# A change to a kernel

A Trainium2 kernel in raw Bass. Each change is traced through the code before it is run; then its result is given, and at the end why.

## The inputs

The reference program's inputs, by name, type and shape:

~~~text
x: float32 [32, 256, 128]
adj: float32 [32, 256, 256]
L0_gnn_w_se: float32 [3, 128]
L0_gnn_b_se: float32 [3]
L0_gnn_conv1_w: float32 [128, 128, 1]
L0_gnn_bn1_g: float32 [128]
L0_gnn_bn1_b: float32 [128]
L0_gnn_bn1_m: float32 [128]
L0_gnn_bn1_v: float32 [128]
L0_gnn_conv2_w: float32 [128, 128, 17]
L0_gnn_bn2_g: float32 [128]
L0_gnn_bn2_b: float32 [128]
L0_gnn_bn2_m: float32 [128]
L0_gnn_bn2_v: float32 [128]
L0_gnn_w_msg: float32 [128, 128]
L0_gnn_b_msg: float32 [128]
L0_gnn_w_ih: float32 [384, 256]
L0_gnn_b_ih: float32 [384]
L0_gnn_w_hh: float32 [384, 128]
L0_gnn_b_hh: float32 [384]
~~~

## The kernel

This version passes the check below. Parts that the changes do not touch are left out, as marked.

~~~python
from contextlib import ExitStack
import numpy as np
import concourse.bass as bass
from concourse import mybir
ALU = mybir.AluOpType
ACT = mybir.ActivationFunctionType
F32 = mybir.dt.float32
F32R = mybir.dt.float32r
P = 128
B = 32
N = 256
TAPS = 17
PAD = 8
EPS = 1e-5
GB = 8
NG = B // GB
C = GB * N
# ... lines 18 to 21 left out
CH = 512
NC = C // CH
MB = N // P
NB = CH // P
TG = TAPS // 4
# ... lines 27 to 32 left out
NSUM = 5
PRODUCTS = [
# ... lines 35 to 38 left out
NP = len(PRODUCTS)
G1, G2, B1, B2, M1, M2, V1, V2, BIR, BIZ, BHR, BHZ, BHN, BIN = range(14)
KAL, KCL, KAR, KCR, KNL, KNR, KNM = range(14, 21)
SEL, IDN = 21, 21 + P
NCST = 21 + 2 * P
ISD1, ISD2, SC1, SC2, SH1, SH2, TM1, TM2, BR, BZ, BH, BSE, BL, BRR, NSC2 = range(15)
# ... lines 45 to 51 stand in the diff
        def sb(name, shape, dt=F32):
            return ctx.enter_context(nc.sbuf_tensor(name, shape, dt))
        def sem(name):
            return ctx.enter_context(nc.semaphore(name))
        x = sb("x", [P, C])
        xs = sb("xs", [P, 2, CH])
        x_hi, x_lo = sb("x_hi", [P, C], F32R), sb("x_lo", [P, C], F32R)
        xn = sb("xn", [P, C // P, P])
        adj = sb("adj", [P, 2, 2, MB, N])
# ... lines 61 to 63 left out
        cw_hi = sb("cw_hi", [P, TAPS + NSUM * TG, P], F32R)
        cw_lo = sb("cw_lo", [P, TAPS + NSUM * TG, P], F32R)
        w_hi, w_lo = sb("w_hi", [P, NW, P], F32R), sb("w_lo", [P, NW, P], F32R)
        z_hi, z_lo = sb("z_hi", [P, ZW], F32R), sb("z_lo", [P, ZW], F32R)
        last_tap = sb("last_tap", [P, 1, P])
        cst = sb("cst", [P, NCST])
        vec = sb("vec", [P, NVEC])
        selb = sb("selb", [3, P])
        bse = sb("bse", [3, 1])
        bmsg = sb("bmsg", [2, P])
        bmsg_r = sb("bmsg_r", [2, P], F32R)
# ... lines 75 to 79 left out
        r, z, hn = sb("r", [P, 2, CH]), sb("z", [P, 2, CH]), sb("hn", [P, 2, CH])
        stats = sb("stats", [P, C // P, 6])
        mv = sb("mv", [P, C // P, 2])
        rstd = sb("rstd", [P, C // P])
        pconst = sb("pconst", [P, 4])
        A = r
        VL, VR = z, hn
# ... lines 87 to 100 stand in the diff
        x_first_loaded = [sem(f"x_first_loaded{s}") for s in range(2)]
        xs_loaded = [sem(f"xs_loaded{s}") for s in range(2)]
        xn_loaded = [sem(f"xn_loaded{k}") for k in range(NC)]
        adj_loaded = [sem(f"adj_loaded{s}") for s in range(2)]
        out_stored = [sem(f"out_stored{k}") for k in range(NC)]
        cst_loaded, bias_loaded, taps_loaded = sem("cst_loaded"), sem("bias_loaded"), sem("taps_loaded")
        small_loaded = [sem("small_loaded0"), sem("small_loaded1")]
        pconst_ready, eps_added, pool_step = sem("pconst_ready"), sem("eps_added"), sem("pool_step")
        vec_ready, bse_spread, setup_step = sem("vec_ready"), sem("bse_spread"), sem("setup_step")
        whi_ready, small_ready, gatesw_ready = sem("whi_ready"), sem("small_ready"), sem("gatesw_ready")
        tapsum_ready, cwhi_ready, cw_ready = sem("tapsum_ready"), sem("cwhi_ready"), sem("cw_ready")
        xhi_ready, x_ready = sem("xhi_ready"), sem("x_ready")
        conv1_done, h_ready = sem("conv1_done"), sem("h_ready")
        u_done, sq_ready, usum_done = sem("u_done"), sem("sq_ready"), sem("usum_done")
        lrhi_ready, lr_ready = sem("lrhi_ready"), sem("lr_ready")
# ... lines 116 to 118 left out
        d_ready, vahi_ready, va_ready = sem("d_ready"), sem("vahi_ready"), sem("va_ready")
# ... lines 120 to 124 left out
        gated_ready, narg_ready, diff_ready, f_ready = (
            sem("gated_ready"), sem("narg_ready"), sem("diff_ready"), sem("f_ready"))
# ... lines 127 to 144 left out
        def f32(ap):
            return ap.bitcast(F32)
        @block.sync
        def _(sp):
            def load_x(g, k):
                sp.dma_start(chunk(x, k), xt_d[g, :, k * CH:(k + 1) * CH]).then_inc(x_loaded[k], 16)
            def load_xs(g, k):
                sp.dma_start(xs[:, k % 2], xt_d[g, :, k * CH:(k + 1) * CH]).then_inc(xs_loaded[k % 2], 16)
            def load_xn(g, k):
                sp.dma_start(xn[:, NB * k:NB * k + NB, :],
                             xn_d[g, :, NB * k:NB * k + NB, :]).then_inc(xn_loaded[k], 16)
            def load_adj(g, pair):
                sp.dma_start(adj[:, pair % 2], adj_d[g, pair]).then_inc(adj_loaded[pair % 2], 16)
            def store(g, k):
                sp.wait_ge(out_ready, 4 * g + k + 1)
                sp.dma_start(out_d[g, :, NB * k:NB * k + NB, :],
                             xn[:, NB * k:NB * k + NB, :]).then_inc(out_stored[k], 16)
            def adj_rest(g):
# ... lines 163 to 169 stand in the diff
            sp.dma_start(bse[:, :], bse_d[:, :]).then_inc(bias_loaded, 16)
            sp.dma_start(selb[:, :], selb_d[:, :]).then_inc(bias_loaded, 16)
            sp.dma_start(bmsg[:, :], bmsg_d[:, :]).then_inc(bias_loaded, 16)
            for k in (2, 3):
                sp.dma_start(x_first[:, k - 2], xt_d[0, :, k * CH:(k + 1) * CH]).then_inc(x_first_loaded[k - 2], 16)
# ... lines 175 to 183 stand in the diff
                load_xn(0, k)
            adj_rest(0)
            with sp.Fori(0, NG - 1) as g:
                for s in range(2):
                    sp.wait_ge(x_ready, 4 * g + s + 3)
                    load_xs(g + 1, s)
                    sp.wait_ge(a_ready, 8 * g + 2 * s + 6)
                    load_adj(g + 1, s)
                for k in range(NC):
                    if k < 2:
                        sp.wait_ge(x_ready, 4 * g + k + 5)
                        load_xs(g + 1, k + 2)
                    sp.wait_ge(diff_ready, 4 * g + k + 1)
# ... lines 197 to 200 left out
                for k in range(NC):
                    sp.wait_ge(out_stored[k], 16 * g + 16)
# ... lines 203 to 205 left out
            for k in range(NC):
                sp.wait_ge(out_stored[k], 16 * NG)
        @block.tensor
        def _(pe):
            def mm(out, lhs, rhs, start=False, stop=False):
                return nc.tensor.matmul(out, lhs, rhs, start=start, stop=stop, skip_group_check=True)
            def three(out, w_h, w_l, v_h, v_l, start, stop):
                mm(out, w_h, v_h, start=start)
                mm(out, w_h, v_l)
                return mm(out, w_l, v_h, stop=stop)
            def conv1(g, k):
                pe.wait_ge(x_ready, 4 * g + k + 1)
                if k >= 2:
                    pe.wait_ge(h_ready, 4 * g + k - 1)
# ... lines 220 to 237 stand in the diff
                pe.wait_ge(x_ready, 4 * g + b // 2 + 1)
                rows = bmsg_r[:, :].rearrange("p (o d) -> p o d", o=1).broadcast_to([2, MB, P])
                mm(msg_bank[:, 0:MB * P], ones_r[:, :], rows, start=True)
                for mb in range(MB):
                    cols = msg_bank[:, mb * P:(mb + 1) * P]
                    mm(cols, nodes(x_hi, b, mb), w_hi[:, WMSG, :])
                    mm(cols, nodes(x_hi, b, mb), w_lo[:, WMSG, :])
                    last = mm(cols, nodes(x_lo, b, mb), w_hi[:, WMSG, :], stop=(mb == MB - 1))
                last.then_inc(msg_done, 1)
            def distances(g, b):
                q, i = b // 4, b % 4
# ... lines 249 to 254 stand in the diff
                              R[rows, q, :], start=True, stop=True)
                last.then_inc(dist_done, 1)
            def gather(g, b):
# ... lines 258 to 265 left out
                for mb in range(MB):
                    last = mm(nmp_bank[pair % 2][:, (b % 2) * N:(b % 2 + 1) * N], msg[:, b % 2, mb, :],
                              A[:, b % 2, mb * N:(mb + 1) * N], start=(mb == 0), stop=(mb == MB - 1))
                last.then_inc(nmp_done, 1)
            def conv2(g, n, first):
                slot, f, extra = PRODUCTS[n]
                if n == 0:
# ... lines 273 to 279 stand in the diff
                if n >= 2:
                    if (n - 2) % 3 == 0:
                        pe.wait_ge(s_ready, 3 * g + (n - 2) // 3 + 1)
                    else:
                        pe.wait_ge(prod_used, 6 * g + (n - 2) - (n - 2) // 3)
                for t in range(TG + extra):
                    w = 4 * t if t == TG else (4 * t + f if f < 4 else TAPS + TG * (f - 4) + t)
                    vh, vl = (V[:, slot, :].rearrange("p (b j) -> p b j", b=GB)[:, :, t:t + NI]
                              for V in (V_hi, V_lo))
                    last = three(conv2_bank[n % 2][:, :], cw_hi[:, w, :], cw_lo[:, w, :], vh, vl, t == 0,
                                 t == TG + extra - 1)
                last.then_inc(conv2_done, 1)
            def mix_stage(g, first):
                if not first:
                    pe.wait_ge(r_ready, 4 * g)
# ... lines 295 to 315 stand in the diff
                    return three(out[:, :], w_hi[:, w, :], w_lo[:, w, :], v[0], v[1], start, stop)
                if k >= 1:
                    pe.wait_ge(r_ready, 4 * g + k)
# ... lines 319 to 328 left out
                if k >= 1:
                    part(r_bank, ICR, ck, stop=True).then_inc(rhn_done, 1)
                    pe.wait_ge(narg_ready, 4 * g + k)
# ... lines 332 to 338 left out
            def turn(g, k):
                pe.wait_ge(f_ready, 4 * g + k + 1)
                if k >= 2:
                    pe.wait_ge(y_ready, 4 * g + k - 1)
                for j in range(NB):
                    last = nc.tensor.transpose(turn_bank[k % 2][:, j * P:(j + 1) * P],
                                               r[:, k % 2, j * P:(j + 1) * P], cst[:, IDN:IDN + P])
                last.then_inc(turn_done, 1)
            def gru_stage(g, last):
                for k in range(NC):
                    gates(g, k)
                    if k >= 1:
                        turn(g, k - 1)
                    if not last:
                        conv1(g + 1, k)
                if last:
                    turn(g, NC - 1)
            pe.wait_ge(bias_loaded, 48)
            mm(bank[2][:, 0:1], selb[:, :], bse[:, :], start=True, stop=True).then_inc(bse_spread, 1)
# ... lines 358 to 363 stand in the diff
                gru_stage(g, False)
                mix_stage(g + 1, False)
            gru_stage(NG - 1, True)
        @block.scalar
        def _(act):
            def v(c):
                return vec[:, c:c + 1]
            def split_x(g, k, first):
                if first and k >= 2:
                    act.wait_ge(x_first_loaded[k - 2], 16)
                    src = x_first[:, k - 2]
                else:
                    act.wait_ge(xs_loaded[k % 2], 32 * g + 16 * (k // 2) + (16 if first else 0))
                    src = xs[:, k % 2]
                if not first:
                    act.wait_ge(gx_done, 4 * g + k - 3)
                nc.scalar.activation(chunk(x_hi, k), src, ACT.Copy).then_inc(xhi_ready, 1)
            def relu1(g, k):
                act.wait_ge(conv1_done, 4 * g + k + 1)
# ... lines 383 to 394 stand in the diff
                    last = nc.scalar.activation(dst, u, ACT.Identity, bias=v(BRR), scale=cst[:, KAR:KAR + 1])
                last.then_inc(lrhi_ready, 1)
            def message(g, b):
                act.wait_ge(msg_done, 8 * g + b + 1)
                if b >= 2:
                    act.wait_ge(nmp_done, 8 * g + b - 1)
                nc.scalar.activation(msg[:, b % 2], msg_bank[:, 0:MB * P].rearrange("p (m d) -> p m d", m=MB),
                                     ACT.Relu).then_inc(msg_ready, 1)
            def weights(g, b):
                act.wait_ge(dist_done, 8 * g + b + 1)
                nc.scalar.activation(A[:, b % 2, :], dist_bank[b % 2][:, :], ACT.Exp).then_inc(exp_ready, 1)
            def sums_hi(g, pair):
                act.wait_ge(nmp_done, 8 * g + 2 * pair + 2)
                nc.scalar.activation(chunk(m_hi, pair), nmp_bank[pair % 2][:, :], ACT.Copy).then_inc(mhi_ready, 1)
            def early_hi(g, k):
                act.wait_ge(h_ready, 4 * g + k + 1)
                nc.scalar.activation(part(V_hi, H3, k), part(H, 3, k), ACT.Copy)
                act.wait_ge(d_ready, 4 * g + k + 1)
                nc.scalar.activation(V_hi[:, D2:D3 + 1, k * QS:(k + 1) * QS], EF[:, k % 2, 8:10, :],
                                     ACT.Copy).then_inc(vahi_ready, 1)
            def late_hi(g, k):
                act.wait_ge(ef_ready, 4 * g + k + 1)
                nc.scalar.activation(V_hi[:, F0:F3 + 1, k * QS:(k + 1) * QS], EF[:, k % 2, 4:8, :], ACT.Copy)
                nc.scalar.activation(V_hi[:, E1:E3 + 1, k * QS:(k + 1) * QS], odd_e(k), ACT.Copy).then_inc(vbhi_ready, 1)
            def shared(g, j):
                act.wait_ge(conv2_done, NP * g + 3 * j + 1)
                if j == 0:
                    act.wait_ge(vb_ready, 4 * g + 3)
                if j == 2:
                    act.wait_ge(prod_used, 6 * g + 2)
                nc.scalar.activation(S[:, j % 2, :], conv2_bank[(3 * j) % 2][:, :], ACT.Identity,
                                     bias=(v(SH2) if j == 0 else 0.0), scale=v(SC2)).then_inc(s_ready, 1)
# ... lines 427 to 456 stand in the diff
                    if not last:
                        split_x(g + 1, k, False)
                    act.wait_ge(rhn_done, 4 * g + k + 1)
                    nc.scalar.activation(r[:, k % 2, :], r_bank[:, :], ACT.Tanh, bias=v(BR), scale=0.5).then_inc(r_ready, 1)
                    nc.scalar.activation(hn[:, k % 2, :], hn_bank[:, :], ACT.Identity, bias=v(BH),
                                         scale=0.5).then_inc(hn_ready, 1)
                    if not last and k >= 1:
                        late_hi(g + 1, k - 1)
                    act.wait_ge(zin_done, 4 * g + k + 1)
                    nc.scalar.activation(z[:, k % 2, :], z_bank[:, :], ACT.Tanh, bias=v(BZ), scale=0.5).then_inc(z_ready, 1)
                    act.wait_ge(narg_ready, 4 * g + k + 1)
                    nc.scalar.activation(hn[:, k % 2, :], hn[:, k % 2, :], ACT.Tanh,
                                         bias=cst[:, BIN:BIN + 1]).then_inc(n_ready, 1)
                    if not last:
# ... lines 471 to 502 stand in the diff
            def rsqrt(dst, src, eps, n):
                shape = [P, dst.shape[1]]
                nc.gpsimd.tensor_tensor(dst, src, eps.broadcast_to(shape), ALU.add).then_inc(eps_added, 1)
                pool.wait_ge(eps_added, n)
                return nc.gpsimd.tensor_tensor(dst, dst, pconst[:, 2:3].broadcast_to(shape), ALU.pow)
# ... lines 508 to 510 left out
            def step(dst, a, b, op):
                nc.gpsimd.tensor_tensor(dst, a, b, op).then_inc(pool_step, 1)
                steps[0] += 1
                pool.wait_ge(pool_step, steps[0])
# ... lines 515 to 518 left out
            rsqrt(pair(vec, ISD1), pair(cst, V1), pconst[:, 0:1], 1).then_inc(eps_added, 1)
# ... lines 520 to 526 left out
            nc.gpsimd.tensor_tensor(vec[:, BH:BH + 1], cst[:, BHN:BHN + 1], half_c, ALU.mult).then_inc(vec_ready, 1)
# ... lines 528 to 533 left out
        def _(dve):
            steps = [0]
            def step(ins):
                steps[0] += 1
                ins.then_inc(setup_step, 1)
                dve.wait_ge(setup_step, steps[0])
            def v(c):
                return vec[:, c:c + 1]
            def con(c, n=P):
                return cst[0:n, c:c + 1]
            TT, TS, STT = nc.vector.tensor_tensor, nc.vector.tensor_scalar, nc.vector.scalar_tensor_tensor
            def setup_small():
                rows = H[:, :, :].rearrange("p c (b j) -> p (c b) j", b=GB)
                nc.vector.memset(rows[:, :, 0:JP], 0.0)
                nc.vector.memset(rows[:, :, JP + NI:J], 0.0)
# ... lines 549 to 572 stand in the diff
                for s, a, b in ((S01, 0, 1), (S23, 2, 3), (S02, 0, 2), (S13, 1, 3)):
                    last = TT(tapsum[s - 4], t[:, :, a, :], t[:, :, b, :], ALU.add)
                step(last)
# ... lines 576 to 582 stand in the diff
                dve.wait_ge(cwhi_ready, n)
                return TT(lo_sums[:, s], tapsum[s], f32(hi_sums[:, s]), ALU.subtract)
            def setup_taps_lo(a, b, n):
                dve.wait_ge(cwhi_ready, n)
                src = taps[:, a:b, :] if b < TAPS else last_tap[:, :, :]
                return TT(cw_lo[:, a:b, :], src, f32(cw_hi[:, a:b, :]), ALU.subtract)
            def split_x(g, k, first):
                dve.wait_ge(xhi_ready, 4 * g + k + 1)
                src = x_first[:, k - 2] if first and k >= 2 else xs[:, k % 2]
                TT(chunk(x_lo, k), src, f32(chunk(x_hi, k)), ALU.subtract).then_inc(x_ready, 1)
# ... lines 593 to 596 left out
            def early_differences(g, k):
                dve.wait_ge(h_ready, 4 * g + k + 1)
                TT(EF[:, k % 2, 8, :], part(H, 2, k), part(H, 3, k), ALU.subtract)
                TT(EF[:, k % 2, 9, :], part(H, 3, k), shifted(0, 1, k)[:, 0], ALU.subtract).then_inc(d_ready, 1)
            def early_lo(g, k):
                cols = slice(k * QS, (k + 1) * QS)
                dve.wait_ge(vahi_ready, 4 * g + k + 1)
                TT(part(V_lo, H3, k), part(H, 3, k), f32(part(V_hi, H3, k)), ALU.subtract)
                TT(V_lo[:, D2:D3 + 1, cols], EF[:, k % 2, 8:10, :], f32(V_hi[:, D2:D3 + 1, cols]),
                   ALU.subtract).then_inc(va_ready, 1)
            def late_differences_e(g, k):
                cols = slice(k * QS, (k + 1) * QS)
                TT(EF[:, k % 2, 0:2, :], H[:, 0:2, cols], H[:, 2:4, cols], ALU.subtract)
                TT(EF[:, k % 2, 2:4, :], H[:, 2:4, cols], shifted(0, 2, k), ALU.subtract).then_inc(e_ready, 1)
            def late_differences_f(g, k):
                dve.wait_ge(e_ready, 4 * g + k + 1)
                first_e = EF[:, k % 2, :, :].rearrange("p a b -> p (a b)")[:, 1:QS + 1]
                TT(EF[:, k % 2, 7, :], EF[:, k % 2, 3, :], first_e, ALU.subtract)
                TT(EF[:, k % 2, 4:7, :], EF[:, k % 2, 0:3, :], EF[:, k % 2, 1:4, :], ALU.subtract).then_inc(ef_ready, 1)
            def late_lo(g, k):
                cols = slice(k * QS, (k + 1) * QS)
                dve.wait_ge(vbhi_ready, 4 * g + k + 1)
                TT(V_lo[:, F0:F3 + 1, cols], EF[:, k % 2, 4:8, :], f32(V_hi[:, F0:F3 + 1, cols]), ALU.subtract)
                TT(V_lo[:, E1:E3 + 1, cols], odd_e(k), f32(V_hi[:, E1:E3 + 1, cols]),
                   ALU.subtract).then_inc(vb_ready, 1)
            def operands(g, q):
                dve.wait_ge(lrhi_ready, 2 * g + q + 1)
                STT(L[:, q, :], f32(L[:, q, :]), con(KNL), VL[:, q, 0:N], ALU.mult, ALU.add)
                STT(R[:, q, :], f32(R[:, q, :]), con(KNR), VR[:, q, 0:N], ALU.mult, ALU.add).then_inc(lr_ready, 1)
            def mask(g, b):
                if b % 2 == 0:
                    dve.wait_ge(adj_loaded[b // 2 % 2], 32 * g + 16 * (b // 4) + 16)
                dve.wait_ge(exp_ready, 8 * g + b + 1)
                TT(A[:, b % 2, :], A[:, b % 2, :], adj[:, b // 2 % 2, b % 2].rearrange("p m n -> p (m n)"),
                   ALU.mult).then_inc(a_ready, 1)
            def sums_lo(g, pair):
                dve.wait_ge(mhi_ready, 4 * g + pair + 1)
                TT(chunk(m_lo, pair), nmp_bank[pair % 2][:, :], f32(chunk(m_hi, pair)),
                   ALU.subtract).then_inc(m_ready, 1)
            def product(g, j, side):
                n = 3 * j + 1 + side
                dve.wait_ge(s_ready, 3 * g + j + 1)
                dve.wait_ge(conv2_done, NP * g + n + 1)
                if j == 0 and side == 0:
                    dve.wait_ge(vb_ready, 4 * g + 4)
                dst = grid(P1[:, side, :]) if j == 0 else inner(2 * (j - 1) + side)
                STT(dst, grid(conv2_bank[n % 2][:, :]), v(NSC2 if side else SC2), grid(S[:, j % 2, :]), ALU.mult,
                    ALU.add).then_inc(prod_used, 1)
            def conv_sum(g, c):
# ... lines 646 to 648 left out
                if c < 2:
                    TT(t, p1, t, ALU.add).then_inc(t_step, 1)
                    dve.wait_ge(t_step, 4 * g + 2 * c + 1)
                    TT(t, t, phase(x, c), ALU.add).then_inc(t_ready, 1)
                    TT(p1, p1, phase(x, c + 2), ALU.add).then_inc(t_step, 1)
                else:
                    dve.wait_ge(t_step, 4 * g + 2 * (c - 2) + 2)
                    TT(t, p1, t, ALU.subtract).then_inc(t_ready, 1)
            def conv_lo(g, c):
                dve.wait_ge(chi_ready, 4 * g + c + 1)
                STT(phase(c_lo, c), inner(c), 0.0, f32(phase(c_hi, c)), ALU.max, ALU.subtract).then_inc(c_ready, 1)
            def rows(k):
                return xn[:, NB * k:NB * k + NB, :]
            def residual(g, k):
                dve.wait_ge(turn_done, 4 * g + k + 1)
                dve.wait_ge(xn_loaded[k], 16 * g + 16)
                STT(rows(k), rows(k), 4.0, turn_bank[k % 2][:, :].rearrange("p (a d) -> p a d", a=NB), ALU.mult,
                    ALU.add).then_inc(y_ready, 1)
            def norm_stats(g, k):
                dve.wait_ge(y_ready, 4 * g + k + 1)
                for j in range(NB):
                    last = nc.vector.bn_stats(stats[:, NB * k + j, :], rows(k)[:, j, :])
                last.then_inc(stats_ready, 1)
            def norm_mean(k):
                for j in range(NB * k, NB * k + NB):
                    last = nc.vector.bn_aggr(mv[:, j, :], stats[:, j, :])
                last.then_inc(mv_ready, 1)
            def normalise(g, k):
                dve.wait_ge(rstd_ready, 4 * g + k + 1)
                for j in range(NB):
                    y, n = rows(k)[:, j, :], NB * k + j
                    last = TS(y, y, mv[:, n, 0:1], rstd[:, n:n + 1], ALU.subtract, ALU.mult)
                last.then_inc(out_ready, 1)
            def mix_stage(g, prev):
                def norm(what, *args):
                    if prev is not None:
# ... lines 685 to 758 stand in the diff
                    if not last and k >= 1:
                        late_lo(g + 1, k - 1)
                    dve.wait_ge(gated_ready, 4 * g + k + 1)
                    dve.wait_ge(zin_done, 4 * g + k + 1)
                    TT(hk, hk, in_bank[:, :], ALU.add).then_inc(narg_ready, 1)
# ... lines 764 to 766 left out
                    TT(rk, chunk(x, k), hk, ALU.subtract).then_inc(diff_ready, 1)
                    dve.wait_ge(diff_ready, 4 * g + k + 1)
                    dve.wait_ge(z_ready, 4 * g + k + 1)
                    STT(rk, zk, -1.0, rk, ALU.add, ALU.mult).then_inc(f_ready, 1)
                    if last and k >= 1:
                        norm_stats(g, k - 1)
                        dve.wait_ge(stats_ready, 4 * g + k)
                        norm_mean(k - 1)
                        if k < NC - 1:
                            normalise(g, k - 1)
                    if not last:
                        early_differences(g + 1, k)
# ... lines 779 to 784 stand in the diff
                    norm_stats(g, NC - 1)
                    dve.wait_ge(stats_ready, 4 * g + NC)
                    norm_mean(NC - 1)
# ... lines 788 to 809 stand in the diff
                mix_stage(g + 1, g)
            gru_stage(NG - 1, True)
def constants():
    con = np.zeros((P, 7), np.float32)
    sel = np.zeros((P, P), np.float32)
    selb = np.zeros((3, P), np.float32)
# ... lines 816 to 828 left out
    return con, sel, selb, np.eye(P, dtype=np.float32)
def kernel(**inputs):
# ... lines 831 to 833 left out
    x, adj = a["x"], a["adj"]
# ... lines 835 to 844 left out
    con, sel, selb, idn = constants()
# ... lines 846 to 864 left out
~~~

## The check

Each version is built for the chip and then run in the instruction-level simulator with its race detector on. The run must end, and the outputs must be finite and agree with the reference within bounds. A version can fail by a data race, a semaphore race, a deadlock, NaN or inf, wrong values, a read of memory that it has not written, or a refusal by the build. The simulator fills memory that was never written with NaN and refuses most reads of bytes that still belong to an earlier tile. The race detector takes semaphore waits and drains, with what follows from them, as order. Queue order serves between TensorE's matmuls and transposes, except in the row-tile case below; on another engine it does not order a compute instruction's write after an earlier compute instruction's read, whatever the distance. It also counts as data races, when nothing orders them, two engines on one PSUM bank and 32-partition quadrant, reads included; two matmuls from different row tiles of one tiling mode into one bank and quadrant; and two Pool instructions in which different Q7 cores both read or both write the same 16 partitions, the cores being counted from each operand's start partition. A wait on an engine's compute instruction covers its earlier compute instructions. Most reads of SBUF or PSUM bytes last written under another tensor's name are refused, padding included.

## Change 1, to the kernel above

~~~diff
--- before.py
+++ after.py
@@ -45,7 +45,8 @@
 NVEC = 15
 W1, WMSG, HHR, HHZ, HHN, ICR, ICZ, ICN, IMR, IMZ, IMN = range(11)
 NW = 11
-SM = 3 + 2 * P
+NF = 3
+SM = 3 + NF * P
 ZW = 224
 def build(nc, xt_d, xn_d, adj_d, wsm_d, wcv_d, cst_d, bmsg_d, bse_d, selb_d, out_d):
     with ExitStack() as ctx:
@@ -87,14 +88,15 @@
         ef = EF[:, :, :, :].rearrange("p u a b -> p (u a b)")
         S = ef[:, 0:2 * CH].rearrange("p (c n) -> p c n", c=2)
         P1 = ef[:, 2 * CH:4 * CH].rearrange("p (c n) -> p c n", c=2)
-        wraw = ef[:, 0:NW * P + 3]
+        w_first = hn[:, 1, 0:SM]
+        w_rest = adj[:, 1, :, :, :].rearrange("p b m n -> p (b m n)")[:, 0:(NW - NF) * P]
         taps = xn
         tapsum = [x[:, i * CH:(i + 1) * CH].rearrange("p (g o) -> p g o", g=TG) for i in range(4)]
         tapsum.append(z[:, 1, :].rearrange("p (g o) -> p g o", g=TG))
         x_first = r
         bank = [ctx.enter_context(nc.psum_tensor(f"bank{i}", [P, CH], F32)) for i in range(8)]
         conv1_bank = nmp_bank = [bank[0], bank[1]]
-        u_bank, dist_bank, msg_bank = bank[2], [bank[3], bank[4]], bank[5]
+        u_bank, dist_bank, msg_bank = [bank[2], bank[4]], [bank[3], bank[4]], bank[5]
         r_bank, z_bank, in_bank, hn_bank = bank[2], bank[3], bank[4], bank[5]
         conv2_bank = turn_bank = [bank[6], bank[7]]
         x_loaded = [sem(f"x_loaded{k}") for k in range(NC)]
@@ -163,7 +165,7 @@
                 for pair in range(2, 4):
                     sp.wait_ge(a_ready, 8 * g + 2 * pair - 2)
                     load_adj(g, pair)
-            sp.dma_start(wraw[:, 0:SM], wsm_d[:, 0:SM]).then_inc(small_loaded[0], 16)
+            sp.dma_start(w_first, wsm_d[:, 0:SM]).then_inc(small_loaded[0], 16)
             load_xs(0, 0)
             sp.dma_start(cst[:, :], cst_d[:, :]).then_inc(cst_loaded, 16)
             load_xs(0, 1)
@@ -175,9 +177,10 @@
             sp.dma_start(taps[:, :, :], wcv_d[:, 0:TAPS - 1, :]).then_inc(taps_loaded, 16)
             sp.dma_start(last_tap[:, :, :], wcv_d[:, TAPS - 1:TAPS, :]).then_inc(taps_loaded, 16)
             load_adj(0, 0)
-            sp.dma_start(wraw[:, SM:], wsm_d[:, SM:]).then_inc(small_loaded[1], 16)
+            sp.dma_start(w_rest, wsm_d[:, SM:]).then_inc(small_loaded[1], 16)
+            sp.wait_ge(gatesw_ready, 1)
             load_adj(0, 1)
-            sp.wait_ge(cw_ready, 4)
+            sp.wait_ge(cw_ready, 5)
             for k in range(NC):
                 load_x(0, k)
             for k in range(NC):
@@ -220,18 +223,16 @@
                 three(conv1_bank[k % 2][:, :], w_hi[:, W1, :], w_lo[:, W1, :], chunk(x_hi, k), chunk(x_lo, k),
                       True, True).then_inc(conv1_done, 1)
             def u_rows(g, q):
-                if q == 1:
-                    pe.wait_ge(lrhi_ready, 2 * g + 1)
                 pe.wait_ge(x_ready, 4 * g + 2 * q + 2)
                 for i in range(4):
                     b = 4 * q + i
                     s = slice(96 - 32 * i, ZW - 32 * i)
-                    last = three(u_bank[:, 0:N], z_hi[:, s], z_lo[:, s], x_hi[:, b * N:(b + 1) * N],
+                    last = three(u_bank[q][:, 0:N], z_hi[:, s], z_lo[:, s], x_hi[:, b * N:(b + 1) * N],
                                  x_lo[:, b * N:(b + 1) * N], i == 0, False)
                 last.then_inc(u_done, 1)
             def u_squares(g, q):
                 pe.wait_ge(sq_ready, 2 * g + q + 1)
-                mm(u_bank[:, 0:N], cst[:, SEL:SEL + P], VL[:, q, 0:N], stop=True).then_inc(usum_done, 1)
+                mm(u_bank[q][:, 0:N], cst[:, SEL:SEL + P], VL[:, q, 0:N], stop=True).then_inc(usum_done, 1)
             def messages(g, b):
                 if b >= 1:
                     pe.wait_ge(msg_ready, 8 * g + b)
@@ -249,6 +250,8 @@
                 pe.wait_ge(lr_ready, 2 * g + q + 1)
                 if b >= 2:
                     pe.wait_ge(exp_ready, 8 * g + b - 1)
+                elif b == 1:
+                    pe.wait_ge(lrhi_ready, 2 * g + 2)
                 rows = slice(32 * i, 32 * i + STACK)
                 for mb in range(MB):
                     last = mm(dist_bank[b % 2][:, mb * N:(mb + 1) * N], L[rows, q, mb * P:(mb + 1) * P],
@@ -273,7 +276,7 @@
                     pe.wait_ge(va_ready, 4 * g + 4)
                 if n == 3:
                     pe.wait_ge(vb_ready, 4 * g + 4)
-                if first and n < 4:
+                if first and n < 5:
                     pe.wait_ge(cw_ready, n + 1)
                 if not first and n < 2:
                     pe.wait_ge(y_ready, 4 * g + n - 1)
@@ -295,21 +298,21 @@
                     pe.wait_ge(hn_ready, 4 * g)
                 u_rows(g, 0)
                 messages(g, 0)
+                if not first:
+                    pe.wait_ge(narg_ready, 4 * g)
+                u_rows(g, 1)
                 u_squares(g, 0)
                 if not first:
                     turn(g - 1, NC - 1)
-                distances(g, 0)
+                u_squares(g, 1)
                 for n in range(NP):
                     conv2(g, n, first)
-                    if n == 0:
-                        u_rows(g, 1)
-                    if n == 1:
-                        u_squares(g, 1)
-                    if n + 1 < GB:
-                        messages(g, n + 1)
-                        distances(g, n + 1)
+                    if 1 <= n < GB:
+                        messages(g, n)
                     if n < GB:
-                        gather(g, n)
+                        distances(g, n)
+                    if n >= 1:
+                        gather(g, n - 1)
             def gates(g, k):
                 xk, mk, ck = ((chunk(a, k), chunk(b, k)) for a, b in ((x_hi, x_lo), (m_hi, m_lo), (c_hi, c_lo)))
                 def part(out, w, v, start=False, stop=False):
@@ -358,6 +361,7 @@
             pe.wait_ge(small_ready, 1)
             for k in range(NC):
                 conv1(0, k)
+            pe.wait_ge(small_ready, 2)
             mix_stage(0, True)
             pe.wait_ge(gatesw_ready, 1)
             with pe.Fori(0, NG - 1) as g:
@@ -383,12 +387,14 @@
                 src = conv1_bank[k % 2][:, :].rearrange("p (b c i) -> p b c i", b=2, c=PH)
                 dst = H[:, :, :].rearrange("p c (b j) -> p b c j", b=GB)[:, 2 * k:2 * k + 2, :, JP:JP + NI]
                 nc.scalar.activation(dst, src, ACT.Relu, bias=v(SH1), scale=v(SC1)).then_inc(h_ready, 1)
-            def squares(g, q):
+            def squares(g, q, first):
                 act.wait_ge(u_done, 2 * g + q + 1)
-                nc.scalar.activation(VL[:, q, 0:N], u_bank[:, 0:N], ACT.Square, bias=v(BSE)).then_inc(sq_ready, 1)
+                if first:
+                    act.wait_ge(small_ready, 3)
+                nc.scalar.activation(VL[:, q, 0:N], u_bank[q][:, 0:N], ACT.Square, bias=v(BSE)).then_inc(sq_ready, 1)
             def operands(g, q):
                 act.wait_ge(usum_done, 2 * g + q + 1)
-                u = u_bank[:, 0:N]
+                u = u_bank[q][:, 0:N]
                 for dst in (VL[:, q, 0:N], L[:, q, :]):
                     nc.scalar.activation(dst, u, ACT.Identity, bias=v(BL), scale=cst[:, KAL:KAL + 1])
                 for dst in (VR[:, q, 0:N], R[:, q, :]):
@@ -427,30 +433,35 @@
             def relu2(g, c):
                 act.wait_ge(t_ready, 4 * g + c + 1)
                 nc.scalar.activation(phase(c_hi, c), inner(c), ACT.Relu).then_inc(chi_ready, 1)
-            def mix_stage(g):
-                squares(g, 0)
+            def mix_head(g, first):
+                squares(g, 0, first)
                 message(g, 0)
+                if not first:
+                    act.wait_ge(f_ready, 4 * g)
+                squares(g, 1, first)
                 operands(g, 0)
-                weights(g, 0)
-                late_hi(g, 3)
-                for b in range(1, GB + 1):
-                    if b in (1, 4, 7):
-                        shared(g, b // 3)
-                    if b == 1:
-                        squares(g, 1)
-                    if b < GB:
-                        message(g, b)
-                        weights(g, b)
-                    if b == 2:
-                        operands(g, 1)
-                    if b in (3, 5, 7):
-                        sums_hi(g, b // 2 - 1)
-                    if b == 6:
-                        relu2(g, 0)
-                    if b == 7:
-                        relu2(g, 1)
-                relu2(g, 2)
-                sums_hi(g, 3)
+                operands(g, 1)
+            def mix_stage(g, first):
+                for n in range(NP):
+                    if n == 0 and first:
+                        weights(g, 0)
+                        taps_hi()
+                        late_hi(g, 2)
+                        shared(g, 0)
+                        late_hi(g, 3)
+                    elif n == 0:
+                        late_hi(g, 3)
+                        shared(g, 0)
+                        weights(g, 0)
+                    elif n % 3 == 0 and n < NP:
+                        shared(g, n // 3)
+                    if n in (5, 6, 8):
+                        relu2(g, {5: 0, 6: 1, 8: 2}[n])
+                    if 1 <= n < GB:
+                        message(g, n)
+                        weights(g, n)
+                    if n in (2, 4, 6, 8):
+                        sums_hi(g, n // 2 - 1)
                 relu2(g, 3)
             def gru_stage(g, last):
                 for k in range(NC):
@@ -471,32 +482,42 @@
                         relu1(g + 1, k)
                         early_hi(g + 1, k)
             act.wait_ge(small_loaded[0], 16)
-            nc.scalar.activation(w_hi[:, 0:2, :], wraw[:, 3:SM].rearrange("p (a b) -> p a b", b=P),
+            nc.scalar.activation(w_hi[:, 0:NF, :], w_first[:, 3:SM].rearrange("p (a b) -> p a b", b=P),
                                  ACT.Copy).then_inc(whi_ready, 1)
             for k in range(NC):
                 split_x(0, k, True)
             act.wait_ge(vec_ready, 1)
-            for k in range(NC):
+            sums = cw_hi[:, TAPS:, :].rearrange("p (s g) o -> p s g o", g=TG)
+            def sum_hi(s):
+                nc.scalar.activation(sums[:, s], tapsum[s], ACT.Copy).then_inc(cwhi_ready, 1)
+            def taps_hi():
+                nc.scalar.activation(cw_hi[:, 0:TAPS - 1, :], taps[:, :, :], ACT.Copy).then_inc(cwhi_ready, 1)
+            def gates_hi():
+                act.wait_ge(small_loaded[1], 16)
+                nc.scalar.activation(w_hi[:, NF:, :], w_rest.rearrange("p (a b) -> p a b", b=P),
+                                     ACT.Copy).then_inc(whi_ready, 1)
+            relu1(0, 0)
+            for k in range(1, NC):
                 relu1(0, k)
-            sums = cw_hi[:, TAPS:, :].rearrange("p (s g) o -> p s g o", g=TG)
+                early_hi(0, k - 1)
+            early_hi(0, NC - 1)
             act.wait_ge(taps_loaded, 32)
             nc.scalar.activation(cw_hi[:, TAPS - 1:TAPS, :], last_tap[:, :, :], ACT.Copy).then_inc(cwhi_ready, 1)
             act.wait_ge(tapsum_ready, 1)
-            nc.scalar.activation(sums[:, 4], tapsum[4], ACT.Copy).then_inc(cwhi_ready, 1)
-            act.wait_ge(small_loaded[1], 16)
-            nc.scalar.activation(w_hi[:, 2:, :], wraw[:, SM:].rearrange("p (a b) -> p a b", b=P),
-                                 ACT.Copy).then_inc(whi_ready, 1)
-            for k in range(NC):
-                early_hi(0, k)
-            for s in (1, 2, 0, 3):
-                nc.scalar.activation(sums[:, s], tapsum[s], ACT.Copy).then_inc(cwhi_ready, 1)
-            nc.scalar.activation(cw_hi[:, 0:TAPS - 1, :], taps[:, :, :], ACT.Copy).then_inc(cwhi_ready, 1)
-            for k in range(NC - 1):
-                late_hi(0, k)
-            mix_stage(0)
+            sum_hi(4)
+            sum_hi(1)
+            mix_head(0, True)
+            sum_hi(2)
+            late_hi(0, 0)
+            sum_hi(0)
+            late_hi(0, 1)
+            gates_hi()
+            sum_hi(3)
+            mix_stage(0, True)
             with act.Fori(0, NG - 1) as g:
                 gru_stage(g, False)
-                mix_stage(g + 1)
+                mix_head(g + 1, False)
+                mix_stage(g + 1, False)
             gru_stage(NG - 1, True)
         @block.gpsimd
         def _(pool):
@@ -549,24 +570,26 @@
                 nc.vector.memset(f32(z_hi[:, :]), 0.0)
                 nc.vector.memset(f32(ones_r[:, :]), 1.0)
                 step(nc.vector.memset(f32(z_lo[:, :]), 0.0))
-                dve.wait_ge(small_loaded[0], 16)
-                ws = wraw[:, 0:3].rearrange("p (o s) -> p o s", o=1).broadcast_to([P, 4, 3])
+                dve.wait_ge(whi_ready, 1)
+                TT(w_lo[:, 0:NF, :], w_first[:, 3:SM].rearrange("p (a b) -> p a b", b=P), f32(w_hi[:, 0:NF, :]),
+                   ALU.subtract).then_inc(small_ready, 1)
+            def setup_distance():
+                ws = w_first[:, 0:3].rearrange("p (o s) -> p o s", o=1).broadcast_to([P, 4, 3])
                 zh, zl = (t[:, 96:116].rearrange("p (q s) -> p q s", q=4)[:, :, 0:3] for t in (z_hi, z_lo))
-                step(nc.vector.tensor_copy(zh, ws))
+                nc.vector.tensor_copy(zh, ws)
+                dve.wait_ge(bias_loaded, 48)
+                step(nc.vector.tensor_copy(bmsg_r[:, :], bmsg[:, :]))
                 TT(zl, ws, f32(zh), ALU.subtract)
-                dve.wait_ge(bias_loaded, 48)
                 dve.wait_ge(cst_loaded, 16)
-                step(nc.vector.tensor_copy(bmsg_r[:, :], bmsg[:, :]))
-                STT(bmsg_r[:, :], f32(bmsg_r[:, :]), con(KNM, 2), bmsg[:, :], ALU.mult, ALU.add)
-                dve.wait_ge(whi_ready, 1)
-                TT(w_lo[:, 0:2, :], wraw[:, 3:SM].rearrange("p (a b) -> p a b", b=P), f32(w_hi[:, 0:2, :]),
-                   ALU.subtract).then_inc(small_ready, 1)
+                STT(bmsg_r[:, :], f32(bmsg_r[:, :]), con(KNM, 2), bmsg[:, :], ALU.mult,
+                    ALU.add).then_inc(small_ready, 1)
+            def setup_bias():
                 dve.wait_ge(bse_spread, 1)
                 step(nc.vector.tensor_copy(v(BSE), bank[2][:, 0:1]))
                 dve.wait_ge(vec_ready, 1)
                 STT(v(BL), v(BSE), con(KAL), con(KCL), ALU.mult, ALU.add)
-                step(STT(v(BRR), v(BSE), con(KAR), con(KCR), ALU.mult, ALU.add))
-                step(TS(v(NSC2), v(SC2), -1.0, None, ALU.mult))
+                STT(v(BRR), v(BSE), con(KAR), con(KCR), ALU.mult, ALU.add)
+                TS(v(NSC2), v(SC2), -1.0, None, ALU.mult).then_inc(small_ready, 1)
             def setup_sums():
                 dve.wait_ge(taps_loaded, 32)
                 t = taps[:, :, :].rearrange("p (g k) o -> p g k o", k=4)
@@ -576,7 +599,7 @@
                 TT(tapsum[4], tapsum[0], tapsum[3], ALU.add).then_inc(tapsum_ready, 1)
             def setup_gates_lo():
                 dve.wait_ge(whi_ready, 2)
-                TT(w_lo[:, 2:, :], wraw[:, SM:].rearrange("p (a b) -> p a b", b=P), f32(w_hi[:, 2:, :]),
+                TT(w_lo[:, NF:, :], w_rest.rearrange("p (a b) -> p a b", b=P), f32(w_hi[:, NF:, :]),
                    ALU.subtract).then_inc(gatesw_ready, 1)
             lo_sums, hi_sums = (c[:, TAPS:, :].rearrange("p (s g) o -> p s g o", g=TG) for c in (cw_lo, cw_hi))
             def setup_sum_lo(s, n):
@@ -685,74 +708,83 @@
                         what(*args)
                 def stats_done(k):
                     norm(lambda: dve.wait_ge(stats_ready, 4 * prev + k + 1))
+                first = prev is None
+                def late(k):
+                    late_differences_e(g, k)
+                    late_differences_f(g, k)
+                    late_lo(g, k)
                 norm(residual, prev, NC - 1)
-                operands(g, 0)
-                if prev is not None:
+                if first:
+                    operands(g, 0)
+                    operands(g, 1)
+                    setup_sum_lo(1, 3).then_inc(cw_ready, 1)
+                    late(0)
+                    setup_sum_lo(2, 4).then_inc(cw_ready, 1)
+                    late(1)
+                    setup_gates_lo()
+                else:
                     late_differences_e(g, 3)
                     late_differences_f(g, 3)
+                    norm_stats(prev, 0)
+                    operands(g, 0)
+                    operands(g, 1)
+                    late_lo(g, 3)
+                    stats_done(0)
                 mask(g, 0)
-                if prev is None:
-                    setup_sum_lo(1, 3).then_inc(cw_ready, 1)
-                    setup_sum_lo(2, 4).then_inc(cw_ready, 1)
-                    late_differences_e(g, 3)
-                    late_differences_f(g, 3)
-                else:
-                    late_lo(g, 3)
-                norm(norm_stats, prev, 0)
-                stats_done(0)
+                norm(norm_mean, 0)
+                if first:
+                    late(2)
+                    late(3)
+                norm(norm_stats, prev, 1)
+                product(g, 0, 0)
+                stats_done(1)
                 mask(g, 1)
-                norm(norm_mean, 0)
-                if prev is None:
-                    late_lo(g, 3)
-                    setup_sum_lo(0, 5)
+                norm(norm_mean, 1)
+                if first:
+                    setup_sum_lo(0, 5).then_inc(cw_ready, 1)
+                norm(normalise, prev, 0)
+                norm(norm_stats, prev, 2)
+                product(g, 0, 1)
+                stats_done(2)
+                mask(g, 2)
+                norm(norm_mean, 2)
+                if first:
                     setup_sum_lo(3, 6)
-                product(g, 0, 0)
-                norm(norm_stats, prev, 1)
-                stats_done(1)
-                mask(g, 2)
-                norm(norm_mean, 1)
-                operands(g, 1)
-                if prev is None:
                     setup_taps_lo(0, TAPS - 1, 7).then_inc(cw_ready, 1)
-                norm(normalise, prev, 0)
-                product(g, 0, 1)
-                norm(norm_stats, prev, 2)
-                stats_done(2)
-                mask(g, 3)
-                norm(norm_mean, 2)
                 sums_lo(g, 0)
                 norm(normalise, prev, 1)
                 norm(norm_stats, prev, 3)
                 stats_done(3)
-                mask(g, 4)
+                mask(g, 3)
                 norm(norm_mean, 3)
                 norm(normalise, prev, 2)
                 for k in range(NC):
                     dve.wait_ge(x_loaded[k], 16 * g + 16)
                 product(g, 1, 0)
-                mask(g, 5)
                 conv_sum(g, 0)
+                mask(g, 4)
                 sums_lo(g, 1)
                 norm(normalise, prev, 3)
                 product(g, 1, 1)
+                conv_sum(g, 1)
+                mask(g, 5)
+                conv_lo(g, 0)
                 mask(g, 6)
-                conv_sum(g, 1)
-                conv_lo(g, 0)
-                mask(g, 7)
                 sums_lo(g, 2)
                 conv_lo(g, 1)
                 product(g, 2, 0)
                 conv_sum(g, 2)
+                mask(g, 7)
                 conv_lo(g, 2)
-                sums_lo(g, 3)
                 product(g, 2, 1)
                 conv_sum(g, 3)
+                sums_lo(g, 3)
                 conv_lo(g, 3)
             def gru_stage(g, last):
                 for k in range(NC):
                     rk, zk, hk = r[:, k % 2, :], z[:, k % 2, :], hn[:, k % 2, :]
-                    if not last:
-                        split_x(g + 1, k, False)
+                    if not last and k == 0:
+                        split_x(g + 1, 0, False)
                     dve.wait_ge(r_ready, 4 * g + k + 1)
                     dve.wait_ge(hn_ready, 4 * g + k + 1)
                     STT(hk, rk, 1.0, hk, ALU.add, ALU.mult).then_inc(gated_ready, 1)
@@ -779,6 +811,7 @@
                         if k < NC - 1:
                             late_differences_e(g + 1, k)
                             late_differences_f(g + 1, k)
+                            split_x(g + 1, k + 1, False)
                         early_lo(g + 1, k)
                 if last:
                     residual(g, NC - 1)
@@ -788,22 +821,22 @@
                     normalise(g, NC - 2)
                     normalise(g, NC - 1)
             setup_small()
-            for k in range(NC):
-                split_x(0, k, True)
+            split_x(0, 0, True)
+            split_x(0, 1, True)
+            setup_distance()
+            split_x(0, 2, True)
+            split_x(0, 3, True)
+            early_differences(0, 0)
+            for k in range(1, NC):
+                if k >= 2:
+                    dve.wait_ge(va_ready, k - 1)
+                early_differences(0, k)
+                early_lo(0, k - 1)
+            early_lo(0, NC - 1)
+            setup_bias()
             setup_sums()
-            setup_gates_lo()
-            dve.wait_ge(gatesw_ready, 1)
-            for k in range(NC):
-                early_differences(0, k)
-                early_lo(0, k)
-                if k == 0:
-                    setup_taps_lo(TAPS - 1, TAPS, 1)
-                if k == 1:
-                    setup_sum_lo(4, 2).then_inc(cw_ready, 1)
-            for k in range(NC - 1):
-                late_differences_e(0, k)
-                late_differences_f(0, k)
-                late_lo(0, k)
+            setup_taps_lo(TAPS - 1, TAPS, 1)
+            setup_sum_lo(4, 2).then_inc(cw_ready, 1)
             mix_stage(0, None)
             with dve.Fori(0, NG - 1) as g:
                 gru_stage(g, False)
~~~

### Trace

1. The hunks in order.
- Constants: `NF = 3`, `SM = 3 + NF * P` = 387.
- Buffers: `w_first` is `hn[:, 1, 0:387]`, `w_rest` is adj slot 1. `u_bank` becomes `[bank[2], bank[4]]`.
- SP: the two small loads are redirected, a `gatesw_ready` wait comes before `load_adj(0, 1)`, and `cw_ready` 4 becomes 5.
- PE: `u_rows`/`u_squares` take a bank per q, `distances` gains `lrhi_ready`, conv2 waits `cw_ready` for n < 5, `mix_stage` is reordered, and a `small_ready` 2 wait is added.
- ACT: `squares` gains `small_ready` 3, `mix_head` is split off, and the prologue is reordered.
- DVE: `setup_small` is divided into `setup_small`, `setup_distance` and `setup_bias`. `mix_stage`, `gru_stage` and the prologue are reordered.

2. Shapes. `hn[:, 1]` has 512 columns, so 387 fit. `adj[:, 1]` holds 2*2*256 = 1024 and `w_rest` needs (11-3)*128 = 1024. Both aliases are views of the same named tensor, so no foreign-name read arises. No SBUF is added.

3. Does something overwrite `w_first` before its last read? ACT `operands(0, 1)` writes `VR[:, 1, 0:N]`, which is `hn[:, 1, 0:256]`. It follows `usum_done` 2, which PE gives after `pe.wait_ge(small_ready, 2)`. That count comes from the last instruction of `setup_distance`, after all reads of `ws` and of the three weight matrices. Closed.

4. Does adj slot 1 get its adjacency too early? SP has `sp.wait_ge(gatesw_ready, 1)`. `setup_gates_lo` gives it after `whi_ready` 2, so both readers of `w_rest` are done. `mask(0, 2)` then waits `adj_loaded[1]` 16. Closed.

5. Counts. `cwhi_ready`: last tap 1, sum4 2, sum1 3, sum2 4, sum0 5, sum3 6, taps 7. The DVE arguments are 1, 2, 3, 4, 5, 6, 7 for the same items. `cw_ready`: sum4 1, sum1 2, sum2 3, sum0 4, taps 5, as SP now expects. Which sum n = 3 uses stands in the left-out `PRODUCTS`, so that one stays undecided.

6. Progress in group 0. DVE `late(3)` waits `vbhi_ready` 4. ACT gives it after `shared(0, 0)`, which needs `conv2_done` 1 and `vb_ready` 3. PE reaches conv2(0) on `va_ready` 4 and `cw_ready` 1, both from the DVE prologue, and `vb_ready` 3 comes from `late(2)`. `squares(0, 0, True)` needs `small_ready` 3, which DVE gives after `early_lo(0, 3)`; its `vahi_ready` 4 comes from ACT before `mix_head`. No cycle is found here.

7. Later groups, bank 4. `u_rows(g, 1)` overwrites `in_bank`. Its last DVE reader gives `narg_ready` 4g, and PE waits for exactly that. `squares(g, 1)` writes `z[:, 1]`, last read by the f instruction of k = 3, and ACT waits `f_ready` 4g. The new `distances(g, 1)` wait, `lrhi_ready` 2g+2, covers ACT's reads of `u_bank[1]` before bank 4 is reused. These close.

8. Bank 2 in the prologue. PE writes `bank[2][:, 0:1]` and increments `bse_spread`. The reader is now in `setup_bias`: `step(nc.vector.tensor_copy(v(BSE), bank[2][:, 0:1]))`. The next writer is PE `u_rows(0, 0)`, into `u_bank[0]` = bank[2], columns 0:256, start at i = 0. Is the read before the write?
- PE order: `conv1(0, 0..3)`, which need `x_ready` up to 4 and `h_ready` up to 2, then `small_ready` 2, then `x_ready` 2, then `u_rows(0, 0)`.
- DVE order: splits 0 and 1, `setup_distance` (`small_ready` 2), splits 2 and 3 (`x_ready` 4), all early differences and early lows, and only then `setup_bias` (`small_ready` 3).

9. Every wait PE passes before `u_rows(0, 0)` is met by increments earlier than `setup_bias`: `x_ready` 4 and `small_ready` 2 come from earlier DVE instructions, and `h_ready` from ACT's relu1. `small_ready` 3 is waited for only by ACT, in `squares`, after `u_done`. So PE may write bank 2 while or before DVE reads it.

10. Did the old order cover this? There the copy stood in `setup_small`, before every `split_x`, so PE's `x_ready` waits covered it. The move drops that cover. The PSUM page of the Trainium skill says that a TensorE write and a VectorE read of one bank and quadrant at once raise a collision, and that a guard must be a semaphore. None orders this pair. DVE must moreover wait for `h_ready` 4 and `vahi_ready` 4 first, so PE is likely to have overwritten column 0 by then, and BSE would be taken from u data.

11. `z[:, 1]` in the prologue. `tapsum[4]` is `z[:, 1, :]`, read by DVE in `setup_sum_lo(4, 2)`. ACT `squares(0, 1, True)` writes `VL[:, 1, 0:N]`, the same bytes. ACT's waits are `u_done` 2 and `small_ready` 3, the latter given in `setup_bias`, before `setup_sums`. `tapsum_ready` covers only the sum's write. Formerly `u_rows(g, 1)` followed conv2(0), which waits `cw_ready` 1; now it precedes it. So this is a second unordered pair, a write after a read across engines.

12. Weighing. The two pairs found here lack any semaphore path: PE `u_rows(0, 0)` against the BSE copy on bank 2, and ACT `squares(0, 1)` against DVE `setup_sum_lo(4, 2)` on `z[:, 1]`. The missing order holds on every schedule, and the bank 2 pair is met first. Wrong values could follow, but the race detector should report the unordered access before that. No deadlock or build refusal shows in the printed lines. The forecast is a data race.

Verdict before the run: it fails with a data race (chance of passing: 3 in 100).

### Result

The version failed with a data race.

~~~text
PsumBankConflict: PSUM bank conflict (core 0): DVE READ(bank2) and the earlier PE WRITE(bank2) both use PSUM bank 2, partitions 0-31, and nothing orders them: the earlier instruction is PE instruction #25 and engine DVE is only synchronized with PE instructions through #13.
Prior Instruction I-255 :  PE Matmult out=[dt.float32@bank2_set:[[512, 128], [1, 256]]] in=[dt.float32r@x_hi_set+768:[[2048, 128], [1, 256]], dt.float32r@z_lo_set:[[224, 128], [1, 128]]] start_tensor_calc=False stop_tensor_calc=False tile_size=(128, 128) tile_position=(0, 0)  update:S[u_done]++1
Current Instruction I-1733 : DVE TensorCopy wait:S[bse_spread]>=1 out=[dt.float32@vec_set+11:[[15, 128], [1, 1]]] in=[dt.float32@bank2_set:[[512, 128], [1, 1]]]  update:S[setup_step]++1
~~~

## Trying a fix

Steps 8 to 10 found this fault: the DVE TensorCopy of BSE from bank2 has no order against the PE Matmult of `u_rows(0, 0)`; DVE knows PE only through #13, not #25. A repair must put the copy before `small_ready` 2. Step 11's pair on `z[:, 1]` needs `cw_ready` 1 before `squares(0, 1)`.

~~~diff
--- before.py
+++ after.py
@@ -439,4 +439,6 @@
                 if not first:
                     act.wait_ge(f_ready, 4 * g)
+                else:
+                    act.wait_ge(cw_ready, 1)
                 squares(g, 1, first)
                 operands(g, 0)
@@ -581,10 +583,10 @@
                 step(nc.vector.tensor_copy(bmsg_r[:, :], bmsg[:, :]))
                 TT(zl, ws, f32(zh), ALU.subtract)
+                dve.wait_ge(bse_spread, 1)
+                step(nc.vector.tensor_copy(v(BSE), bank[2][:, 0:1]))
                 dve.wait_ge(cst_loaded, 16)
                 STT(bmsg_r[:, :], f32(bmsg_r[:, :]), con(KNM, 2), bmsg[:, :], ALU.mult,
                     ALU.add).then_inc(small_ready, 1)
             def setup_bias():
-                dve.wait_ge(bse_spread, 1)
-                step(nc.vector.tensor_copy(v(BSE), bank[2][:, 0:1]))
                 dve.wait_ge(vec_ready, 1)
                 STT(v(BL), v(BSE), con(KAL), con(KCL), ALU.mult, ALU.add)
~~~

PE waits for `small_ready` 2 before `u_rows(0, 0)`, so the copy now precedes that write. `cw_ready` 1 follows the last reads of `tapsum[4]` by both ACT and DVE, and ACT has already given the `cwhi_ready` 2 it depends on, so no cycle arises. `bse_spread` comes from PE's first matmul. No count changes. The remaining risk is a third unordered pair behind left-out aliases or in the reordered later groups. Chance of passing: 77 in 100.

The patched version passed the check.

The pass confirms the two orders together; neither hunk was run alone, and the patched version was not run on a chip. The patch cures the fault. What it adds is order: `small_ready` 2 now also follows the copy, and `squares(0, 1, True)` waits for `setup_sum_lo(4, 2)`. "A repair must put the copy before `small_ready` 2" is too strong: PE waiting for `small_ready` 3 before `mix_stage(0, True)` would also order it. That the `z[:, 1]` pair "needs `cw_ready` 1" is too strong as well: with `setup_bias` placed after `setup_sum_lo(4, 2)`, the wait for `small_ready` 3 would order that pair.

## Why change 1 failed

The deciding rule stands in the check and in the Trainium skill's PSUM page: accesses by two engines to one bank and quadrant need a semaphore between them. In the passing kernel the copy preceded the splits whose `x_ready` PE waits for. On a chip an overlap raises `PSUM_COLLISION`; if PE runs first, the copy takes u data as BSE. No chip run shows either.

The trace in hindsight. Steps 8 to 10 decided it and hold: the message names the pair they found. Step 2's "the same named tensor" is wrong if it is read as one tensor for both aliases: `w_first` is a view of `hn` and `w_rest` of `adj`. Its conclusion stands, because each is read under the name it was loaded under.

Step 11's second pair, on `z[:, 1]`, follows from the code, but no run reported it, because the first run stopped earlier. The patched version orders it with `act.wait_ge(cw_ready, 1)`.

Step 5 left the sum used at n = 3 open because `PRODUCTS` is left out. The patched version's pass supports the `cw_ready` counts in the simulator only.

To carry over. When a PSUM access is moved later on its engine, or the next access by another engine to the same bank and quadrant is moved earlier, recheck the waits that ordered the two: increments that came after the first access may now come before it. Do the same for a scratch buffer in SBUF, where two reads by different engines need no order.
